# A change to a kernel

A Trainium2 kernel in raw Bass. Each change is traced through the code before it is run; then its result is given, and at the end why.

## The inputs

From the reference program:

~~~python
kernel_name = 'mk_recurrent_d2_jaxref_r8_4ca49e'
~~~

The reference program's inputs, by name, type and shape:

~~~text
L0_attn_x: float32 [2, 1024, 256]
L0_attn_W_Q: float32 [256, 256]
L0_attn_W_K: float32 [128, 256]
L0_attn_W_V: float32 [128, 256]
L0_attn_W_O: float32 [256, 256]
L0_ffn_lut: float32 [16]
L0_ffn_gate_idx: int32 [688, 256]
L0_ffn_up_idx: int32 [688, 256]
L0_ffn_down_idx: int32 [256, 688]
L1_attn_Wx: float32 [256, 256]
L1_attn_Ww: float32 [256, 256]
L1_attn_bw: float32 [256]
L1_attn_Wk: float32 [256, 256]
L1_attn_Wv: float32 [256, 256]
L1_attn_Wr: float32 [256, 256]
L1_attn_Wout: float32 [256, 256]
L1_attn_gamma: float32 [256]
L1_attn_beta: float32 [256]
L1_ffn_gate_w: float32 [8, 256]
L1_ffn_expert_gate: float32 [8, 176, 256]
L1_ffn_expert_up: float32 [8, 176, 256]
L1_ffn_expert_down: float32 [8, 256, 176]
L1_ffn_shared_gate: float32 [352, 256]
L1_ffn_shared_up: float32 [352, 256]
L1_ffn_shared_down: float32 [256, 352]
~~~

## The kernel

This version passes the check below. Parts that the changes do not touch are left out, as marked.

~~~python
from contextlib import ExitStack
import concourse.bass as bass
from concourse import mybir
F32 = mybir.dt.float32
F32R = mybir.dt.float32r
BF16 = mybir.dt.bfloat16
I32 = mybir.dt.int32
U32 = mybir.dt.uint32
ALU = mybir.AluOpType
ACT = mybir.ActivationFunctionType
AX_X = mybir.AxisListType.X
AX_XY = mybir.AxisListType.XY
P = 128
B, S, E = 2, 1024, 256
T = B * S
NT = T // P
KC = E // P
BLK = 512
NB = T // BLK
TPB = BLK // P
HEADS, G, HD = 16, 2, 16
KV = HEADS // G
HALF = HD // 2
NPART = 2
HI, LO = range(NPART)
Q_SLOTS = (HI, HI, LO)
K_SLOTS = (LO, HI, HI)
NROW = len(Q_SLOTS) * HD
NAUG = NROW + NPART
HEAD_ROWS = 64
# ... lines 31 to 33 left out
LUT = 16
# ... lines 35 to 38 left out
GUW = 2 * FULL + HALF_P + REST
# ... lines 40 to 46 left out
WN = NE * EW + SW
NXR_EARLY, NXR = 4, 10
XW = E + 4
NTL = (2 * T + NE * (P - 1)) // P
class Mem:
    pass
def parts(n, size):
    return [(i, min(size, n - i)) for i in range(0, n, size)]
def program(nc, a):
    with ExitStack() as ctx:
        m = Mem()
        off = [16512]
        def at(name, shape, dt, offset):
            return nc.alloc_sbuf_tensor_at(name, shape, dt, offset=offset)
        def sem(name):
            return ctx.enter_context(nc.semaphore(name))
        def front_sem(name):
            m.front.append(nc.alloc_semaphore(name))
            return m.front[-1]
        m.front = []
        m.front_sem = front_sem
        m.at, m.sem = at, sem
        m.psum = ctx.enter_context(nc.psum_tensor("psum", [P, 8, BLK], F32))
        m.bank = [m.psum[:, i, :] for i in range(8)]
        base = 16512
        m.x = at("x_tok", [P, NT, E], F32, base)
        m.base = base + NT * E * 4
        b = m.base
        m.xTh = at("xTh", [P, KC, T], F32R, b)
        m.xTl = at("xTl", [P, KC, T], F32R, b + KC * T * 4)
        b += 2 * KC * T * 4
        m.ident = at("ident", [P, P], F32, b)
        m.rstd0 = at("rstd", [P, NT], F32, b + 512)
        m.mv = at("mv", [P, NT, 2], F32, b + 640)
        b += 1024
# ... lines 82 to 88 stand in the diff
        m.y_rows = nc.dram_tensor("y_rows", (2 * T + NTL * P, E), F32, kind="Internal").ap()
        m.rec_rows = nc.dram_tensor("rec_rows", (B * KV, G * S), F32, kind="Internal").ap()
        qkv_stage(nc, m, a)
        attention_stage(nc, m, a)
        ffn_stage(nc, m, a)
        time_mix_scales(nc, m)
        time_mix_in_stage(nc, m, a)
        nc.clear_and_free_semaphores(m.front)
        nc.all_engine_barrier()
        time_mix_stage(nc, m, a)
        experts_stage(nc, m, a)
def qkv_stage(nc, m, a):
    at, sem, bank = m.at, m.sem, m.bank
    b = m.l0
    m.VS = at("VS", [P, NT, KV, VW], F32, b); b += NT * KV * VW * 4
    m.wo = at("wo_raw", [P, KC, E], F32, b); b += KC * E * 4
    m.p0 = b
    NQ = E + 2 * P + P
    wraw = at("wqkv_raw", [P, KC, NQ], F32, b); b += KC * NQ * 4
    wh = at("wqkv_h", [P, KC, NQ], F32R, b); b += KC * NQ * 4
    wl = at("wqkv_l", [P, KC, NQ], F32R, b); b += KC * NQ * 4
    cos = at("cos", [P, S], F32, b); b += S * 4
    cosk = at("cosk", [P, S], F32, b); b += S * 4
    sin = at("sin", [P, S], F32, b); b += S * 4
    sink = at("sink", [P, S], F32, b); b += S * 4
    xn = at("xn", [P, 2, TPB, E], F32, b); b += 2 * TPB * E * 4
    prod = at("rope_prod", [P, 6, BLK], F32, b); b += 6 * BLK * 4
    m.rot_at = b
    rot = at("rotated", [P, 2, BLK], F32, b); b += 3 * BLK * 4
    st = at("bn_st", [P, NT, 6], F32, b); b += NT * 6 * 4
    ve = at("var_eps", [P, NT], F32, b); b += NT * 4
    nmean = at("minus_mean", [P, NT], F32, b); b += NT * 4
    shift = at("minus_mean_rstd", [P, NT], F32, b); b += NT * 4
    mhalf = at("minus_half", [P, TPB], F32, b); b += 32
    assert b <= nc.sbuf_usable_end, b
    m.qkv_end = b
    local = m.front_sem
# ... lines 126 to 132 left out
    prod_q, prod_k, rot_ready, part_hi, part_lo = (
        local(n) for n in ("prod_q", "prod_k", "rot_ready", "part_hi", "part_lo"))
    kd_ready, kd_hi, kd_lo = local("kd_ready"), local("kd_hi"), local("kd_lo")
    m.kd_out = kd_out = local("kd_out")
# ... lines 137 to 145 left out
    part_at = m.part_at = m.qk_at - 2 * 3 * NPART * BLK * 4
    assert b <= part_at, b
    part = at("part", [P, 2, 3, NPART, BLK], F32R, part_at)
    krot = [at("k_rotated0", [P, BLK], F32, m.rot_at + 2 * BLK * 4), at("k_rotated1", [P, BLK], F32, m.p0)]
    kd = at("k_diff", [P, BLK], F32, m.p0 + BLK * 4)
    kdl = at("k_diff_l", [P, BLK], F32R, m.p0 + BLK * 4)
    kdh = at("k_diff_h", [P, BLK], F32R, m.qkv_end)
    assert 2 * BLK * 4 <= KC * NQ * 4
    LOADS = m.LOADS = 2 * G
    def load_qk(queue, n, heads=range(G)):
        bb, kv = divmod(n, KV)
        q = n % NQK
        if n >= NQK:
            queue.wait_ge(m.s_ps, (n - NQK + 1) * (S // P) * (G * S // BLK))
        seq = slice(bb * S, (bb + 1) * S)
        for g in heads:
            rows = slice(g * HEAD_ROWS, g * HEAD_ROWS + NROW)
            queue.dma_start(m.KS[q][rows, :].bitcast(F32),
                            m.k_rows[kv * HD:(kv + 1) * HD, :, seq].rearrange("r s t -> (r s) t")).then_inc(m.qk_in[q], 16)
            queue.dma_start(m.QS[q][rows, :].bitcast(F32),
                            m.q_rows[(kv * G + g) * HALF:(kv * G + g + 1) * HALF, :, :, seq]
                            .rearrange("d u s t -> (d u s) t")).then_inc(m.qk_in[q], 16)
    m.load_qk = load_qk
    wh_ready = sem("wh_ready")
    OUTS = m.OUTS = 3 * NPART
    V_BANK = (0, 1, 2, 3)
    TURN_BANK = (0, 2, 2, 0)
    Q_AT = {HI: slice(0, 2), LO: slice(2, 3)}
    K_AT = {LO: slice(0, 1), HI: slice(1, 3)}
    def block_out(sp, tb):
        cols = slice(tb * BLK, (tb + 1) * BLK)
        for i in range(NPART):
            for u in range(3):
                if i == 0:
                    sp.wait_ge(part_hi, 3 * tb + u + 1)
                else:
                    sp.wait_ge(part_lo, 3 * tb + u + 1)
                if u < 2:
                    dst = m.q_rows[:, u, Q_AT[i], cols]
                else:
                    dst = m.k_rows[:, K_AT[i], cols]
                src = part[:, tb % 2, u, i, :].bitcast(F32).unsqueeze(1).broadcast_to([P, dst.shape[1], BLK])
# ... lines 188 to 211 stand in the diff
        for u in range(3):
            act.wait_ge(rot_ready, 3 * tb + u + 1)
            if tb >= 2:
                act.wait_ge(part_out[tb % 2], 16 * OUTS * (tb // 2))
            nc.scalar.activation(part[:, tb % 2, u, 0, :], rotated(tb, u), ACT.Copy).then_inc(part_hi, 1)
    def take_v(act, tb):
        act.wait_ge(v_ps, tb + 1)
        act.wait_ge(const_ready, 2)
        for i in range(TPB):
            nc.scalar.activation(m.VS[:, tb * TPB + i, :, 0:HD],
                                 bank[V_BANK[tb]][:, i * P:(i + 1) * P].rearrange("p (k d) -> p k d", k=KV),
                                 ACT.Copy).then_inc(v_out, 1)
    def low_parts(pool, tb):
        for u in range(3):
            pool.wait_ge(part_hi, 3 * tb + u + 1)
            nc.gpsimd.tensor_tensor(part[:, tb % 2, u, 1, :], rotated(tb, u), part[:, tb % 2, u, 0, :],
                                    ALU.subtract).then_inc(part_lo, 1)
    def rope(dve, tb):
        pos = slice((tb % (S // BLK)) * BLK, (tb % (S // BLK) + 1) * BLK)
        if tb == 0:
            dve.wait_ge(tab_in, 64)
        if tb >= 1:
            dve.wait_ge(rot_ready, 3 * tb)
        dve.wait_ge(q_ps, tb + 1)
        nc.vector.tensor_tensor(prod[:, 0, :], bank[4][:], cos[:, pos], ALU.mult).then_inc(prod_q, 1)
        nc.vector.tensor_tensor(prod[:, 1, :], bank[5][:], sin[:, pos], ALU.mult).then_inc(prod_q, 1)
        nc.vector.tensor_tensor(prod[:, 2, :], bank[5][:], cos[:, pos], ALU.mult).then_inc(prod_q, 1)
        nc.vector.tensor_tensor(prod[:, 3, :], bank[4][:], sin[:, pos], ALU.mult).then_inc(prod_q, 1)
        dve.wait_ge(k_ps, tb + 1)
        nc.vector.tensor_tensor(prod[:, 4, :], bank[6][:], cosk[:, pos], ALU.mult).then_inc(prod_k, 1)
        nc.vector.tensor_tensor(prod[:, 5, :], bank[7][:], sink[:, pos], ALU.mult).then_inc(prod_k, 1)
        if tb >= 1:
            dve.wait_ge(part_lo, 3 * tb)
        dve.wait_ge(prod_q, 4 * tb + 4)
        nc.vector.tensor_tensor(rot[:, 0, :], prod[:, 0, :], prod[:, 1, :], ALU.subtract).then_inc(rot_ready, 1)
        nc.vector.tensor_tensor(rot[:, 1, :], prod[:, 2, :], prod[:, 3, :], ALU.add).then_inc(rot_ready, 1)
        dve.wait_ge(prod_k, 2 * tb + 2)
        if tb >= NB // 2:
            dve.wait_ge(kd_ready, 1)
        nc.vector.tensor_tensor(krot[tb % 2][:], prod[:, 4, :], prod[:, 5, :], ALU.add).then_inc(rot_ready, 1)
    m.block_out, m.part_lo = block_out, part_lo
    m.v_out, m.prod_q, m.prod_k = v_out, prod_q, prod_k
# ... lines 254 to 256 left out
                         a["x"].rearrange("(n p) f -> p n f", p=P)[:, g * TPB:(g + 1) * TPB, :]).then_inc(x_in[g], 16)
        sp.dma_start(cos[:], a["cos"]).then_inc(tab_in, 16)
        sp.dma_start(sin[:], a["sin"]).then_inc(tab_in, 16)
        sp.dma_start(cosk[:], a["cosk"]).then_inc(tab_in, 16)
        sp.dma_start(sink[:], a["sink"]).then_inc(tab_in, 16)
        sp.dma_start(m.wo[:], a["wo"].rearrange("(c p) n -> p c n", p=P)).then_inc(m.wo_in, 16)
        for tb in range(S // BLK):
            block_out(sp, tb)
    def project_scalar(act):
        act.dma_start(m.ident[:], a["ident"]).then_inc(id_in, 16)
        act.dma_start(wraw[:], a["wqkv"].rearrange("(c p) n -> p c n", p=P)).then_inc(w_in, 16)
        act.wait_ge(w_in, 16)
        nc.scalar.activation(wh[:], wraw[:], ACT.Copy).then_inc(wh_ready, 1)
        def take_xt(g):
            for kc in range(KC):
                act.wait_ge(xt_ps, g * KC + kc + 1)
                nc.scalar.activation(m.xTh[:, kc, g * BLK:(g + 1) * BLK], bank[TURN_BANK[g] + kc][:],
                                     ACT.Copy).then_inc(xt_hi, 1)
        def scale(g):
            act.wait_ge(shift_ready, g + 1)
            if g >= 2:
                act.wait_ge(xt_ps, KC * (g - 1))
            for i in range(TPB):
                n = g * TPB + i
                nc.scalar.activation(xn[:, g % 2, i, :], m.x[:, n, :], ACT.Identity, bias=shift[:, n:n + 1],
                                     scale=m.rstd0[:, n:n + 1]).then_inc(xn_ready, 1)
        scale(0)
        scale(1)
        take_xt(0)
        take_xt(1)
        scale(2)
        scale(3)
        take_v(act, 0)
        cut(act, 0)
        take_xt(2)
# ... lines 292 to 298 stand in the diff
        m.load_qk(act, 0, (1,))
        cut(act, 2)
        act.wait_ge(kd_out, 32)
        m.load_diff(act, 0)
        take_v(act, 2)
        take_v(act, 3)
        cut(act, 3)
    def project_gpsimd(pool):
        def inverse(g):
            pool.wait_ge(const_ready, 1)
            pool.wait_ge(var_ready, 2 * (g + 1))
            nc.gpsimd.tensor_tensor(m.rstd0[:, g * TPB:(g + 1) * TPB], ve[:, g * TPB:(g + 1) * TPB], mhalf[:],
                                    ALU.pow).then_inc(rstd_ready, 1)
            pool.wait_ge(rstd_ready, g + 1)
            nc.gpsimd.tensor_tensor(shift[:, g * TPB:(g + 1) * TPB], nmean[:, g * TPB:(g + 1) * TPB],
                                    m.rstd0[:, g * TPB:(g + 1) * TPB], ALU.mult).then_inc(shift_ready, 1)
        nc.gpsimd.memset(mhalf[:], -0.5).then_inc(const_ready, 1)
        nc.gpsimd.memset(m.VS[:], 1.0).then_inc(const_ready, 1)
        for i in range(NQK - 1):
            nc.gpsimd.memset(m.KS[i][:].bitcast(F32), 1.0).then_inc(ones_ready, 1)
        inverse(0)
        pool.wait_ge(wh_ready, 1)
        nc.gpsimd.tensor_tensor(wl[:], wraw[:], wh[:], ALU.subtract).then_inc(w_ready, 1)
        inverse(1)
# ... lines 323 to 333 stand in the diff
            for i in range(g * TPB, (g + 1) * TPB):
                nc.vector.bn_stats(st[:, i, :], m.x[:, i, :]).then_inc(stats, 1)
            dve.wait_ge(stats, (2 * g + 1) * TPB)
            for i in range(g * TPB, (g + 1) * TPB):
                nc.vector.bn_aggr(m.mv[:, i, :], st[:, i, :]).then_inc(stats, 1)
            dve.wait_ge(stats, (2 * g + 2) * TPB)
            nc.vector.tensor_scalar(nmean[:, g * TPB:(g + 1) * TPB], m.mv[:, g * TPB:(g + 1) * TPB, 0], -1.0, None,
                                    ALU.mult).then_inc(var_ready, 1)
            nc.vector.tensor_scalar(ve[:, g * TPB:(g + 1) * TPB], m.mv[:, g * TPB:(g + 1) * TPB, 1], EPS, None,
                                    ALU.add).then_inc(var_ready, 1)
        def low(g):
            for kc in range(KC):
                dve.wait_ge(xt_hi, g * KC + kc + 1)
                cols = slice(g * BLK, (g + 1) * BLK)
                nc.vector.tensor_tensor(m.xTl[:, kc, cols], bank[TURN_BANK[g] + kc][:], m.xTh[:, kc, cols],
                                        ALU.subtract).then_inc(xt_lo, 1)
        statistics(0)
        statistics(1)
        low(0)
        statistics(2)
        low(1)
        statistics(3)
        rope(dve, 0)
        rope(dve, 1)
        low(2)
        low(3)
        rope(dve, 2)
        rope(dve, 3)
    def project_tensor(pe):
        pe.wait_ge(id_in, 16)
        def turn(g):
            pe.wait_ge(xn_ready, TPB * (g + 1))
            for kc in range(KC):
                if g == 2:
                    pe.wait_ge(xt_lo, KC + kc + 1)
# ... lines 369 to 374 left out
        def project_qk(tb):
# ... lines 376 to 379 left out
            for j in range(4):
                if tb >= 1 and j == 0:
                    pe.wait_ge(prod_q, 4 * tb)
                if tb >= 1 and j == 2:
                    pe.wait_ge(prod_k, 2 * tb)
# ... lines 385 to 412 left out
def three(nc, out, operands, start=True, stop=True):
    n = len(operands)
    for i, (lh, ll, rh, rl) in enumerate(operands):
        nc.tensor.matmul(out, ll, rh, start=start and i == 0, stop=False)
        nc.tensor.matmul(out, lh, rl, start=False, stop=False)
        mm = nc.tensor.matmul(out, lh, rh, start=False, stop=stop and i == n - 1)
    return mm
def attention_stage(nc, m, a):
    at, sem, bank = m.at, m.sem, m.bank
    NG = B * KV
    NTT = S // P
    NJ = G * S // BLK
    NST = G * S // P
    b = m.p0
    QS, KS, qk_in, load_qk = m.QS, m.KS, m.qk_in, m.load_qk
    wtmp = at("lut_tmp", [P, 2, m.PIECE], F32, b); b += 2 * m.PIECE * 4
    LAG = 2
    NPT = LAG * NJ + 2
    pt = at("probs_t", [P, NPT, BLK], F32, b); b += NPT * BLK * 4
    m.probs_end = b
    b = m.p0 + 34304
    osb = at("o_sb", [P, 2, BLK], F32, b); b += 2 * BLK * 4
    m.ctxT = at("ctxT", [P, KC, T], F32, b); b += KC * T * 4
    m.after_ctx = b
    rec = at("rec_b", [P, 2, S], F32, b); b += 2 * S * 4
    mx = at("row_max", [P, 2, 32], F32, b); b += 2 * 32 * 4
    mT = at("row_max_t", [P, 32], F32, b); b += 32 * 4
    mres = at("max_res", [P, 1, 32], F32, b); b += 32 * 4
    mpt = at("max_parts", [P, NPART, 32], F32R, b); b += NPART * 32 * 4
    den = at("den", [P, NST], F32, b); b += NST * 4
    rden = at("rden", [P, NST], F32, b); b += NST * 4
    m.p1 = b = max(b, m.qkv_end)
    NLUT, NPIECE, PIECE = m.NLUT, m.NPIECE, m.PIECE
    idx = at("lut_idx", [P, NLUT], I32, b)
    down_at = b + KC * GUW * 4
    m.fh = at("ffn_h", [P, NLUT], F32R, b); b += NLUT * 4
    wsum_at = b
    wsum = at("lut_sum", [P, NLUT], F32, b)
    m.fl = at("ffn_l", [P, NLUT], F32R, b); b += NLUT * 4
# ... lines 452 to 464 stand in the diff
    max_ps, max_done, mt_done, mp_done, mp_out, m_in = (
        m.front_sem(n) for n in ("max_ps", "max_done", "mt_done", "mp_done", "mp_out", "m_in"))
    m.s_ps = sem("s_ps")
    s_ps, p_ready, pv_done, o_done = m.s_ps, sem("p_ready"), sem("pv_done"), sem("o_done")
    o_out, den_out, den_in, rden_ready, rden_out, rec_in, norm_done = (
# ... lines 470 to 476 stand in the diff
    AHEAD = 10
    def paired(n, t):
        return (2, 3, 0, 1) if (n + 1) * NST + AHEAD + G * t < NG * NST else (2, 0, 3, 1)
    FIRST, PLAIN = NST + AHEAD, 4
# ... lines 481 to 502 stand in the diff
    def ring(i):
        return SP[i % 3]
    def leave(sp, n):
        bb, kv = divmod(n, KV)
        sp.wait_ge(o_done, n + 1)
        ct, r = kv // 4, kv % 4 * G * HD
        sp.dma_start(m.den_rows[n].rearrange("(j s) -> j s", j=NJ),
                     osb[HD:P:32, n % 2, :]).then_inc(den_out, 16)
        for j in range(NJ):
            g, half = divmod(j, NJ // G)
            sp.dma_start(m.ctxT[r + g * HD:r + (g + 1) * HD, ct,
                                bb * S + half * BLK:bb * S + (half + 1) * BLK],
                         osb[32 * j:32 * j + HD, n % 2, :]).then_inc(o_out, 16)
        sp.wait_ge(den_out, 16 * (n + 1))
        if n >= 1:
            sp.wait_ge(rden_ready, n)
        sp.dma_start(den[:], m.den_rows[n].rearrange("(p c) -> p c", p=P)).then_inc(den_in, 16)
    def spread(sp, n):
        bb, kv = divmod(n, KV)
        r = kv % 4 * G * HD
        sp.wait_ge(rden_ready, n + 1)
        if n >= 1:
            sp.wait_ge(rec_in, 16 * G * n)
        sp.dma_start(m.rec_rows[n].rearrange("(p c) -> p c", p=P), rden[:]).then_inc(rden_out, 16)
        sp.wait_ge(rden_out, 16 * (n + 1))
        if n >= 8:
            sp.wait_ge(norm_done, n // 4 - 1)
        for g in range(G):
            sp.dma_start(rec[r + g * HD:r + (g + 1) * HD, (n // 4) % 2, :],
                         m.rec_rows[n, g * S:(g + 1) * S].rearrange("(o s) -> o s", o=1)
                         .broadcast_to([HD, S])).then_inc(rec_in, 16)
    def normalize(pool, c):
        bb, ct = divmod(c, KC)
        pool.wait_ge(o_out, 16 * NJ * 4 * (c + 1))
        pool.wait_ge(rec_in, 16 * G * 4 * (c + 1))
        v = m.ctxT[:, ct, bb * S:(bb + 1) * S]
        nc.gpsimd.tensor_tensor(v, v, rec[:, c % 2, :], ALU.mult).then_inc(norm_done, 1)
    def take_o(act, n):
        act.wait_ge(pv_done, NTT * NJ * (n + 1))
        if n >= 2:
            act.wait_ge(o_out, 16 * NJ * (n - 1))
            act.wait_ge(den_out, 16 * (n - 1))
        nc.scalar.activation(osb[:, n % 2, :], OB[:], ACT.Copy).then_inc(o_done, 1)
    def invert(dve, n):
        dve.wait_ge(den_in, 16 * (n + 1))
        if n >= 1:
            dve.wait_ge(rden_out, 16 * n)
        nc.vector.reciprocal(rden[:], den[:]).then_inc(rden_ready, 1)
    m.leave, m.spread, m.normalize, m.invert, m.NG = leave, spread, normalize, invert, NG
    m.norm_done = norm_done
    m.f_hi, m.f_lo, m.lut_add, m.wsum = f_hi, f_lo, lut_add, wsum
    def place_max(queue, n):
        queue.wait_ge(mp_done, NPART * (n + 1))
        for q in range(4):
            queue.dma_start(m.m_rows[n].rearrange("i (c q s) -> q c i s", q=4, s=32)[q],
                            mpt[32 * q:32 * q + NST, :, :].bitcast(F32)).then_inc(mp_out, 16)
        queue.wait_ge(mp_out, 64 * (n + 1))
        for g in range(G):
            queue.dma_start(QS[n % NQK][g * HEAD_ROWS + NROW:g * HEAD_ROWS + NAUG, :].bitcast(F32),
                            m.m_rows[n, :, g * S:(g + 1) * S]).then_inc(m_in, 16)
    def attend_sync(sp):
        m.project_sync(sp)
# ... lines 565 to 571 stand in the diff
        load_diff(sp, 1)
        load_qk(sp, 2)
# ... lines 574 to 582 stand in the diff
        for n in range(NG):
            if n == 0:
# ... lines 585 to 591 stand in the diff
                leave(sp, n - 1)
            if n == 1:
# ... lines 594 to 601 stand in the diff
                spread(sp, n - 1)
    def look_add(pool, k):
        c, v = divmod(k, LUT)
        if v == 0:
            return
        slot = c * (LUT - 1) + v - 1
        pool.wait_ge(lut_prod, k + 1)
        if slot >= 1:
            pool.wait_ge(lut_add, slot)
        w = wsum[:, c * PIECE:(c + 1) * PIECE]
        nc.gpsimd.tensor_tensor(w, w, wtmp[:, slot % 2, :], ALU.add).then_inc(lut_add, 1)
    def low_part(pool, c):
        cols = slice(c * PIECE, (c + 1) * PIECE)
        if c == 0:
            pool.wait_ge(f_hi, 1)
            nc.gpsimd.tensor_tensor(m.wol[:], m.wo[:], m.woh[:], ALU.subtract).then_inc(f_lo, 1)
        pool.wait_ge(f_hi, c + 2)
        nc.gpsimd.tensor_tensor(m.fl[:, cols], wsum[:, cols], m.fh[:, cols], ALU.subtract).then_inc(f_lo, 1)
    def max_parts(pool, n):
        pool.wait_ge(mt_done, n + 1)
        nc.gpsimd.tensor_scalar(mres[:, 0, :], mT[:], -1.0, None, ALU.mult).then_inc(mres_done, 1)
        pool.wait_ge(mres_done, n + 1)
        if n >= 1:
            pool.wait_ge(mp_out, 64 * n)
        nc.gpsimd.tensor_copy(mpt[:, 0, :], mres[:, 0, :]).then_inc(mp_done, 1)
        pool.wait_ge(mp_done, NPART * n + 1)
        nc.gpsimd.tensor_tensor(mpt[:, 1, :], mres[:, 0, :], mpt[:, 0, :], ALU.subtract).then_inc(mp_done, 1)
    def attend_gpsimd(pool):
        m.project_gpsimd(pool)
        max_parts(pool, 0)
        for n in range(NG):
            for k in range(4 * n, 4 * n + 4 if n < NG - 2 else LUT * NPIECE if n == NG - 2 else 0):
                look_add(pool, k)
                if n + 1 < NG and k == 4 * n + 1:
                    max_parts(pool, n + 1)
            if n % 4 == 1 and n > 4:
                low_part(pool, n // 4 - 1)
                normalize(pool, n // 4 - 1)
    def take_high(act, c):
        cols = slice(c * PIECE, (c + 1) * PIECE)
        act.wait_ge(lut_add, (c + 1) * (LUT - 1))
        nc.scalar.activation(m.fh[:, cols], wsum[:, cols], ACT.Copy).then_inc(f_hi, 1)
    def part_above(act, k):
# ... lines 645 to 657 stand in the diff
                    act.wait_ge(m.wo_in, 16)
                    nc.scalar.activation(m.woh[:], m.wo[:], ACT.Copy).then_inc(f_hi, 1)
                else:
                    take_high(act, n // 4 - 1)
            for i in range(NTT * NJ):
                k = n * NTT * NJ + i
                if i == LAG * NJ - 1 and n >= 1:
                    take_o(act, n - 1)
                act.wait_ge(s_ps, k + 1)
                if k >= NPT:
                    act.wait_ge(pv_done, k - NPT + 1)
                if n == NG - 1 and i == NTT * NJ // 2:
# ... lines 670 to 678 stand in the diff
        dve.wait_ge(mx_zero, 1)
        def row_max(n, i):
            k = n * NST + i
            dve.wait_ge(max_ps, k + 1)
            if i == 0 and n >= 2:
                dve.wait_ge(mt_done, n - 1)
# ... lines 685 to 692 stand in the diff
                nc.vector.tensor_reduce(out, m.psum[:, j:j + 2, :], AX_XY, ALU.max).then_inc(max_done, 1)
        def turn_max(n):
            dve.wait_ge(max_done, NST * (n + 1))
            if n == 0:
                dve.wait_ge(m.part_lo, 3 * NB)
            if n >= 1:
                dve.wait_ge(mres_done, n)
            nc.vector.transpose(mT[:], mx[:, n % 2, :]).then_inc(mt_done, 1)
        def look_up(k):
            c, v = divmod(k, LUT)
            cols = slice(c * PIECE, (c + 1) * PIECE)
            if k == 0:
                dve.wait_ge(lut_in, 16)
                dve.wait_ge(idx_in, 16)
                dve.wait_ge(max_done, FIRST)
# ... lines 708 to 715 stand in the diff
                                    lut[:, v:v + 1], ALU.is_equal, ALU.mult).then_inc(lut_prod, 1)
        for i in range(NST + AHEAD):
            row_max(i // NST, i % NST)
            if i == NST - 1:
                turn_max(0)
        for n in range(NG):
            for i in range(NST):
                k = (n + 1) * NST + AHEAD + i
                if k < NG * NST:
                    row_max(k // NST, k % NST)
                    if k % NST == NST - 1:
                        turn_max(k // NST)
                if i == 12 and n >= 1:
                    invert(dve, n - 1)
                if n < NG - 2 and i % 4 == 0:
                    look_up(4 * n + i // 4)
                elif n == NG - 2 and i % 2 == 1:
                    look_up(4 * n + i // 2)
        last = slice((NPIECE - 1) * PIECE, NLUT)
        dve.wait_ge(f_hi, NPIECE + 1)
        nc.vector.tensor_tensor(m.fl[:, last], wsum[:, last], m.fh[:, last], ALU.subtract).then_inc(f_lo, 1)
    def attend_tensor(pe):
        m.project_tensor(pe)
        pe.wait_ge(m.ones_ready, NQK)
        def rows(g, n):
            return slice(g * HEAD_ROWS, g * HEAD_ROWS + n)
        def maximum(k, h):
            if k >= NG * NST:
                return
            n, i = divmod(k, NST)
            if i == 0 and h == 0:
                pe.wait_ge(qk_in[n % NQK], 16 * m.LOADS * (n // NQK + 1))
            back = 4 if k < FIRST else 2
            if k >= back and h == 0:
                pe.wait_ge(max_done, k - back + 1)
            if k == 1 and h == 0:
                pe.wait_ge(m.v_out, NT)
            if k == 2 and h == 0:
                pe.wait_ge(m.prod_q, 4 * NB)
                pe.wait_ge(m.prod_k, 2 * NB)
# ... lines 756 to 764 stand in the diff
                mm.then_inc(max_ps, 1)
        def scores(n, t, i):
            k = (n * NTT + t) * NJ + i
            g, half = divmod(paired(n, t)[i], NJ // G)
            if t == 0 and i == 0:
                pe.wait_ge(m_in, 16 * G * (n + 1))
            if k >= 3:
                pe.wait_ge(p_ready, k - 2)
            nc.tensor.matmul(ring(k)[:], KS[n % NQK][rows(g, NAUG), t * P:(t + 1) * P],
                             QS[n % NQK][rows(g, NAUG), half * BLK:(half + 1) * BLK],
                             start=True, stop=True).then_inc(s_ps, 1)
        def weigh(n, t):
            bb, kv = divmod(n, KV)
            for i in range(NJ):
                k = (n * NTT + t) * NJ + i
                j = paired(n, t)[i]
                pe.wait_ge(p_ready, k + 1)
                if t == 0 and i == 0 and n >= 1:
                    pe.wait_ge(o_done, n)
                nc.tensor.matmul(OB[32 * j:32 * (j + 1), :], m.VS[:, bb * NTT + t, kv, :], pt[:, k % NPT, :],
                                 start=(t == 0), stop=(t == NTT - 1)).then_inc(pv_done, 1)
        fh = m.fh[:, 0:KC * GUW].rearrange("p (c n) -> p c n", c=KC)
        fl = m.fl[:, 0:KC * GUW].rearrange("p (c n) -> p c n", c=KC)
        first = slice(0, BLK)
        def up_two(j):
            c, r = divmod(j, 6)
            w, r = divmod(r, 3)
            if j == 0:
                pe.wait_ge(f_hi, NPIECE)
                pe.wait_ge(f_lo, NPIECE)
                pe.wait_ge(max_done, NG * NST)
            cols = slice(w * FULL + c * P, w * FULL + (c + 1) * P)
            for i in (2 * r, 2 * r + 1):
                kc, term = divmod(i, 3)
                lhs = fl if term == 0 else fh
# ... lines 800 to 804 left out
        for k in range(FIRST):
            maximum(k, 0)
            maximum(k, 1)
        for n in range(NG):
            for t in range(NTT):
                k = (n + 1) * NST + AHEAD + G * t
# ... lines 811 to 822 left out
                early = n * NTT + t - (NG * NTT - 6 * NEARLY)
                if early >= 0:
                    up_two(early)
        for t in range(NTT - LAG, NTT):
            weigh(NG - 1, t)
    m.attend_sync, m.attend_gpsimd, m.attend_scalar, m.attend_vector, m.attend_tensor = (
        attend_sync, attend_gpsimd, attend_scalar, attend_vector, attend_tensor)
    m.take_o, m.pv_done, m.PV_ALL = take_o, pv_done, NG * NTT * NJ
def ffn_stage(nc, m, a):
    at, sem, bank = m.at, m.sem, m.bank
# ... lines 833 to 844 left out
    b = max(b, m.probs_end)
    sg = at("f_silu", [P, 2, BLK], F32, b); b += 2 * BLK * 4
    m.xb = at("x_norm2", [P, NT, E], F32, m.after_ctx - KC * T * 4)
    assert b <= m.after_ctx - KC * T * 4
    zero = at("zero_rows", [P, E], F32, b); b += E * 4
    unused = at("unused_marks", [P, NTL, 4], F32, b); b += NTL * 16
    assert b <= m.after_ctx - KC * T * 4
# ... lines 852 to 856 left out
    assert b <= m.p1
# ... lines 858 to 871 left out
    assert b <= nc.sbuf_usable_end, b
# ... lines 873 to 908 left out
    def ffn_sync(sp):
        m.attend_sync(sp)
        m.leave(sp, m.NG - 1)
        m.spread(sp, m.NG - 1)
        sp.wait_ge(m.f_lo, m.NPIECE + 1)
        for j, n in enumerate(("wx_t", "ww", "wk", "wr", "wv", "wout")):
            sp.dma_start(raw[:, j, :, :], a[n].rearrange("(c p) n -> p c n", p=P)).then_inc(w_in, 16)
        sp.dma_start(m.ident1[:], a["ident"]).then_inc(c_in, 16)
        for j, n in enumerate(("gamma", "beta", "bw")):
# ... lines 918 to 930 left out
    def ffn_gpsimd(pool):
        m.attend_gpsimd(pool)
        m.normalize(pool, m.NG // 4 - 1)
# ... lines 934 to 939 left out
    def ffn_scalar(act):
# ... lines 941 to 945 left out
        for tb in range(NB):
            for c, (i0, n) in enumerate(pieces):
# ... lines 948 to 954 left out
                if k == 0:
                    m.take_o(act, m.NG - 1)
# ... lines 957 to 976 left out
    def ffn_vector(dve):
# ... lines 978 to 983 left out
        for tb in range(NB):
            for c, (i0, n) in enumerate(pieces):
# ... lines 986 to 988 left out
                if k == 2:
                    m.invert(dve, m.NG - 1)
# ... lines 991 to 1026 left out
    def ffn_tensor(pe):
        m.attend_tensor(pe)
        def slot_free(tb, c):
            q = tb * NQ + c - 2
            if q >= 0:
                t0, c0 = divmod(q, NQ)
# ... lines 1033 to 1087 left out
        for tb in range(NB):
# ... lines 1089 to 1135 left out
LH, LD = 4, 64
NCH = 2 * B
# ... lines 1138 to 1145 left out
def group(t, g):
    bb, ct = divmod(g, KC)
    return t[:, ct, bb * S:(bb + 1) * S]
def time_mix_scales(nc, m):
    at, sem = m.at, m.sem
# ... lines 1151 to 1238 left out
def time_mix_in_stage(nc, m, a):
    at, sem, bank = m.at, m.sem, m.bank
# ... lines 1241 to 1245 left out
    assert b <= m.l0 + 2 * KC * T * 4
    b = m.p3
    yh = at("y_h", [P, KC, T], F32R, b); b += KC * T * 4
    assert b <= m.after_ctx - KC * T * 4
# ... lines 1250 to 1255 left out
    assert b <= (nc.sbuf_usable_end - WN * 4) // 32 * 32 - 9 * NT * NE * 4
    b = (nc.sbuf_usable_end - WN * 4) // 32 * 32
    xt = at("x_norm_t", [P, KC, BLK], F32, b); b += KC * BLK * 4
    assert b <= m.w1
# ... lines 1260 to 1265 left out
    before = at("before", [P, P + NE], F32, b); b += (P + NE) * 4
# ... lines 1267 to 1276 left out
    assert b <= m.w1 + 6 * KC * E * 4
# ... lines 1278 to 1281 left out
    assert b <= m.wout_at
# ... lines 1283 to 1292 left out
    assert b <= nc.sbuf_usable_end, b
# ... lines 1294 to 1352 left out
    ITEMS = [("w", 0), ("k", 0), ("r", 0), ("w", 1), ("k", 1), ("r", 1), ("v", 0), ("v", 1)]
    NIT = len(ITEMS)
    RING = 5
    def taken_by(kind):
        return "act" if kind in "wr" else "dve"
# ... lines 1358 to 1363 left out
    def take(eng, k, tb):
        kind, i = ITEMS[k % NIT]
        cols = slice(tb * BLK, (tb + 1) * BLK)
        eng.wait_ge(pr_ps, k + 1)
        if kind == "w":
            nc.scalar.activation(m.D[:, i, cols], rbank(k), ACT.Sigmoid, bias=nbw[:, i:i + 1],
                                 scale=-1.0).then_inc(act_out, 1)
        elif kind == "r":
            nc.scalar.activation(m.R[:, i, cols], rbank(k), ACT.Sigmoid).then_inc(act_out, 1)
        elif kind == "k":
# ... lines 1374 to 1377 left out
    with nc.Block() as block:
# ... lines 1379 to 1612 left out
        def _(pe):
# ... lines 1614 to 1662 left out
            def project(g, first, end):
# ... lines 1664 to 1667 left out
                for i, (kind, c) in enumerate(ITEMS[first:end], first):
# ... lines 1669 to 1671 left out
                    if kind == "v":
# ... lines 1673 to 1677 left out
                    else:
                        w = "wkr".index(kind)
# ... lines 1680 to 1709 left out
def time_mix_stage(nc, m, a):
    at, sem, bank = m.at, m.sem, m.bank
# ... lines 1712 to 1723 left out
    assert b <= m.rt_at, b
# ... lines 1725 to 1788 left out
    def take_y(act, g):
        act.wait_ge(ty_ps, g + 1)
        bb, ct = divmod(g, KC)
        nc.scalar.activation(yh[:, ct, bb * S:(bb + 1) * S], m.psum[:, 2 * (g % 2):2 * (g % 2) + 2, :]
                             .rearrange("p b c -> p (b c)"), ACT.Copy).then_inc(tyh_done, 1)
    def mix_scalar(act):
# ... lines 1795 to 1812 left out
        for g in range(NCH):
            act.wait_ge(r_done, NCH + g + 1)
            for h in range(NH):
                rows = slice(h * LD, (h + 1) * LD)
                nc.scalar.activation(R2[g][rows, h, :], group(m.R, g)[rows, :], ACT.Copy).then_inc(r2_in, 1)
# ... lines 1818 to 1824 left out
        for g in range(NCH):
            act.wait_ge(r_done, SMALL * NCH + g + 1)
            for h in range(NH):
                rows = slice(h * LD, (h + 1) * LD)
                nc.scalar.activation(group(m.R, g)[rows, :], R2[g][rows, h, :], ACT.Copy).then_inc(r_back, 1)
# ... lines 1830 to 1889 left out
    def low_y(dve, g):
        dve.wait_ge(tyh_done, g + 1)
        dve.wait_ge(kt_ps, NCH)
        bb, ct = divmod(g, KC)
        v = slice(bb * S, (bb + 1) * S)
# ... lines 1895 to 1978 left out
    def mix_tensor(pe):
# ... lines 1980 to 2026 left out
        def update(g):
            bb, ct = divmod(g, KC)
# ... lines 2029 to 2031 left out
            for c in range(NC - 1):
                for h in range(NH):
                    ch = slice(h * LD, (h + 1) * LD)
                    mm = nc.tensor.matmul(bank[6 + g % 2][ch, c * LD:(c + 1) * LD], kT[g % 2][:, c, ch],
                                          m.V[:, bb * NC + c, ct * P + h * LD:ct * P + (h + 1) * LD],
                                          start=True, stop=True)
            mm.then_inc(u_ps, 1)
        def output(g):
            bb, ct = divmod(g, KC)
# ... lines 2041 to 2045 left out
            for c in range(NC):
                for h in range(NH):
                    nc.tensor.matmul(out(c, h), m.V[:, bb * NC + c, ct * P + h * LD:ct * P + (h + 1) * LD],
# ... lines 2049 to 2110 left out
def experts_stage(nc, m, a):
    at, sem, bank = m.at, m.sem, m.bank
# ... lines 2113 to 2121 left out
    assert b <= m.p3
    wh, wl = m.wh, m.wl
    y = at("y_token", [P, 2, NT, E], F32, m.p3)
    assert 2 * NT * E <= NE * EW
# ... lines 2126 to 2132 left out
    own, first_choice, other_choice, w1, w2, wt, idf = (at(n, [P, NTL], F32, b + 160 * i) for i, n in enumerate(names))
    b += 7 * 160
    ids = at("ids", [P, NTL], U32, b); b += 160
    assert b <= m.raw_at
# ... lines 2137 to 2171 left out
    assert NTL % AT_ONCE == 0
    LAST = (NB - 1) * TPB
    PIECES = [(tb * TPB, (tb + 1) * TPB) for tb in range(NB - 1)] + [(LAST, LAST + 2), (LAST + 2, NT)]
    with nc.Block() as block:
        @block.sync
        def _(sp):
# ... lines 2178 to 2189 left out
            for tb in range(NB):
                for c in range(2):
                    rows = slice(c * T + tb * BLK, c * T + (tb + 1) * BLK)
                    sp.dma_start(y[:, c, tb * TPB:(tb + 1) * TPB, :], m.y_rows[rows, :].rearrange("(n p) f -> p n f", p=P)
                                 ).then_inc(y_in[tb], 16)
            for i, (first, end) in enumerate(PIECES):
# ... lines 2196 to 2418 left out
        def _(pe):
            m.mix_tensor(pe)
            def slot_free(q):
                if q >= 2:
                    tb, i = divmod(q - 2, NQ)
# ... lines 2424 to 2523 left out
def kernel(**inputs):
# ... lines 2525 to 2528 left out
    def rows(*arrays):
        return np.concatenate(arrays, 0)
# ... lines 2531 to 2533 left out
    k_rows, k_rows_turned = ([((u + turn) % 2 * HALF + d) * KV + kv for kv in range(KV) for d in range(HALF)
                              for u in range(2)] for turn in range(2))
    v_rows = [d * KV + kv for kv in range(KV) for d in range(HD)]
    freq = np.float32(1.0) / np.float32(10000.0) ** (np.arange(HALF, dtype=np.float32) * np.float32(2.0) / np.float32(HD))
# ... lines 2538 to 2540 left out
    cos_k, sin_k = (np.tile(np.repeat(t[:HALF], 2, 0), (KV, 1)) for t in (cos, sin))
    sin_k.reshape(KV, HALF, 2, S)[:, :, 0] *= -1
# ... lines 2543 to 2549 left out
    def no_entry(v, n):
        return np.full((n, v.shape[1]), LUT, v.dtype)
    down_idx, gate_idx, up_idx = i["L0_ffn_down_idx"].T, i["L0_ffn_gate_idx"], i["L0_ffn_up_idx"]
    rest = rows(down_idx[FULL:], no_entry(down_idx, HALF_P - REST))
    def by_part(w, n):
        return rows(w, gap(w, n * P - w.shape[0])).reshape(n, P, w.shape[1]).transpose(1, 0, 2).reshape(P, n * w.shape[1])
    def twice(w):
        rest = rows(w[P:], gap(w, HALF_P - ER))
        return rows(w[:P], rest, rest)
    pieces = []
    for gate, up, down in [(*(i[f"L1_ffn_expert_{n}"][e] for n in ("gate", "up", "down")),) for e in range(NE)] + [
            (i["L1_ffn_shared_gate"], i["L1_ffn_shared_up"], i["L1_ffn_shared_down"])]:
        down = twice(down.T) if down.shape[1] == EI else down.T
        pieces += [by_part(rows(gate, up).T, KC), by_part(down, (down.shape[0] + P - 1) // P)]
    experts_w = np.concatenate(pieces, 1)
    upto = np.arange(NE)[:, None] >= np.arange(NE)[None, :]
    tri8 = np.tile(rows(upto, upto & ~np.eye(NE, dtype=bool)).astype(np.float32).reshape(1, -1) * P, (P, 1))
    p = np.arange(P)
    tile, expert = p // NE, p % NE
    before = np.concatenate([(tile[:, None] < tile[None, :]) & (expert[:, None] == expert[None, :]),
                             expert[:, None] == np.arange(NE)[None, :]], 1).astype(np.float32)
# ... lines 2571 to 2575 left out
    arrays = dict(
        x=i["L0_attn_x"].reshape(T, E), ident=np.eye(P, dtype=np.float32),
        wqkv=rows(i["L0_attn_W_Q"][q_rows], i["L0_attn_W_K"][k_rows], i["L0_attn_W_K"][k_rows_turned],
                  i["L0_attn_W_V"][v_rows]).T,
        cos=cos, sin=sin, cosk=cos_k, sink=sin_k, wo=i["L0_attn_W_O"].T, lut=i["L0_ffn_lut"],
        gu_idx=rows(gate_idx[:FULL], up_idx[:FULL], gate_idx[FULL:], no_entry(gate_idx, HALF_P - REST), up_idx[FULL:]).T,
        down_idx=rows(down_idx[:FULL], rest, rest),
# ... lines 2583 to 2591 left out
    a = {n: nc.dram_tensor(n, v.shape, mybir.dt.from_np(v.dtype), kind="ExternalInput").ap()
         for n, v in arrays.items()}
    a["out"] = nc.dram_tensor("out", (T, E), F32, kind="ExternalOutput").ap()
    program(nc, a)
    result = run_bass_kernel_spmd(nc, [arrays], core_ids=[0])
    return result.results[0]["out"].reshape(B, S, E)
~~~

## The check

Each version is built for the chip and then run in the instruction-level simulator with its race detector on. The run must end, and the outputs must be finite and agree with the reference within bounds. A version can fail by a data race, a semaphore race, a deadlock, NaN or inf, wrong values, a read of memory that it has not written, or a refusal by the build. The simulator fills memory that was never written with NaN and refuses most reads of bytes that still belong to an earlier tile.

## Change 1, to the kernel above

~~~diff
--- before.py
+++ after.py
@@ -82,7 +82,7 @@
         m.l0 = b
         m.q_rows = nc.dram_tensor("q_rows", (HEADS * HALF, 2, len(Q_SLOTS), T), F32, kind="Internal").ap()
         m.k_rows = nc.dram_tensor("k_rows", (KV * HD, len(K_SLOTS), T), F32, kind="Internal").ap()
-        m.kd_rows = nc.dram_tensor("kd_rows", (KV * HD, len(K_SLOTS), B * BLK), F32, kind="Internal").ap()
+        m.kd_rows = nc.dram_tensor("kd_rows", (KV * HD, len(K_SLOTS), BLK), F32, kind="Internal").ap()
         m.m_rows = nc.dram_tensor("m_rows", (B * KV, NPART, G * S), F32, kind="Internal").ap()
         m.den_rows = nc.dram_tensor("den_rows", (B * KV, G * S), F32, kind="Internal").ap()
         m.x_rows = nc.dram_tensor("x_rows", (NTL * P, XW), F32, kind="Internal").ap()
@@ -188,24 +188,20 @@
                 sp.dma_start(dst, src).then_inc(part_out[tb % 2], 16)
     def rotated(tb, u):
         return rot[:, u, :] if u < 2 else krot[tb % 2][:]
-    def difference(pool, bb):
-        pool.wait_ge(rot_ready, 6 * bb + 6)
-        if bb >= 1:
-            pool.wait_ge(kd_out, 32 * bb)
+    def difference(pool):
+        pool.wait_ge(rot_ready, 6)
         nc.gpsimd.tensor_tensor(kd[:], krot[0][:], krot[1][:], ALU.subtract).then_inc(kd_ready, 1)
-    def difference_high(act, bb):
-        act.wait_ge(kd_ready, bb + 1)
-        if bb >= 1:
-            act.wait_ge(kd_out, 32 * bb)
+    def difference_high(act):
+        act.wait_ge(kd_ready, 1)
         nc.scalar.activation(kdh[:], kd[:], ACT.Copy).then_inc(kd_hi, 1)
-    def difference_low(pool, bb):
-        pool.wait_ge(kd_hi, bb + 1)
+    def difference_low(pool):
+        pool.wait_ge(kd_hi, 1)
         nc.gpsimd.tensor_tensor(kdl[:], kd[:], kdh[:], ALU.subtract).then_inc(kd_lo, 1)
-    def difference_out(sp, bb):
-        sp.wait_ge(kd_hi, bb + 1)
-        sp.wait_ge(kd_lo, bb + 1)
+    def difference_out(sp):
+        sp.wait_ge(kd_hi, 1)
+        sp.wait_ge(kd_lo, 1)
         for i, src in ((HI, kdh), (LO, kdl)):
-            dst = m.kd_rows[:, K_AT[i], bb * BLK:(bb + 1) * BLK]
+            dst = m.kd_rows[:, K_AT[i], :]
             sp.dma_start(dst, src[:].bitcast(F32).unsqueeze(1).broadcast_to([P, dst.shape[1], BLK])).then_inc(kd_out, 16)
     m.difference_out, m.difference_high = difference_out, difference_high
     def cut(act, tb):
@@ -292,7 +288,7 @@
         take_v(act, 1)
         cut(act, 1)
         take_xt(3)
-        difference_high(act, 0)
+        difference_high(act)
         for i in range(2):
             act.wait_ge(part_out[i], 16 * OUTS)
         act.wait_ge(ones_ready, NQK)
@@ -323,11 +319,11 @@
         inverse(2)
         inverse(3)
         nc.gpsimd.memset(m.KS[NQK - 1][:].bitcast(F32), 1.0).then_inc(ones_ready, 1)
-        for bb in range(B):
-            for tb in (2 * bb, 2 * bb + 1):
-                low_parts(pool, tb)
-            difference(pool, bb)
-            difference_low(pool, bb)
+        for tb in range(NB):
+            low_parts(pool, tb)
+            if tb == 1:
+                difference(pool)
+                difference_low(pool)
     def project_vector(dve):
         def statistics(g):
             dve.wait_ge(x_in[g], 16)
@@ -452,13 +448,12 @@
     m.woh = at("wo_h", [P, KC, E], F32R, b); b += KC * E * 4
     m.wol = at("wo_l", [P, KC, E], F32R, b); b += KC * E * 4
     m.w1 = b
-    KD = [at(f"KD{i}", [P, BLK], F32R, o) for i, o in enumerate((down_at, down_at + BLK * 4, m.probs_end, b))]
-    b += BLK * 4
-    lut = at("lut", [P, LUT], F32, m.probs_end + 2 * BLK * 4)
+    KD = [at(f"KD{i}", [P, BLK], F32R, down_at + i * BLK * 4) for i in range(2)]
+    lut = at("lut", [P, LUT], F32, m.probs_end + BLK * 4)
     assert b <= m.qk_at, b
     relus = [at(f"relu{i}", [P, BLK], F32, o) for i, o in enumerate(
-        (m.probs_end + BLK * 4, down_at + 2 * BLK * 4, wsum_at, wsum_at + BLK * 4))]
-    assert m.probs_end + 2 * BLK * 4 + LUT * 4 <= m.p0 + 34304 and wsum_at + 2 * BLK * 4 <= m.part_at
+        (m.probs_end, down_at + 2 * BLK * 4, wsum_at, wsum_at + BLK * 4))]
+    assert m.probs_end + BLK * 4 + LUT * 4 <= m.p0 + 34304 and wsum_at + 2 * BLK * 4 <= m.part_at
     lut_in, idx_in, lut_prod, lut_add, f_hi, f_lo = (
         sem(n) for n in ("lut_in", "idx_in", "lut_prod", "lut_add", "f_hi", "f_lo"))
     mx_zero = sem("mx_zero")
@@ -470,7 +465,7 @@
         sem(n) for n in ("o_out", "den_out", "den_in", "rden_ready", "rden_out", "rec_in", "norm_done"))
     mres_done = sem("mres_done")
     relu_done = m.front_sem("relu_done")
-    kd_in = [m.front_sem(f"kd_in{i}") for i in range(4)]
+    kd_in = [m.front_sem(f"kd_in{i}") for i in range(2)]
     gu_ps = m.gu_ps = sem("gu_ps")
     NEARLY = 2
     m.NEARLY = NEARLY
@@ -481,22 +476,11 @@
     def pair(k):
         return 2 * (k % 4) if k < FIRST else 2 * (k % 2)
     def by_relu(k):
-        return PLAIN <= k < FIRST or k % 4 == 3 and k >= FIRST
-    def relu_number(k):
-        return k - PLAIN if k < FIRST else FIRST - PLAIN + (k - FIRST) // 4
-    def diff_tile(n):
-        return n if n < 2 else 2 + n % 2
+        return PLAIN <= k < FIRST
     def load_diff(queue, n):
-        bb, kv = divmod(n, KV)
-        q = diff_tile(n)
-        if n == 2:
-            queue.wait_ge(m.prod_k, 2 * NB)
-        if n >= 4:
-            queue.wait_ge(max_done, (n - 1) * NST)
-        for g in range(G) if n < 2 else (1,):
-            queue.dma_start(KD[q][g * HEAD_ROWS:g * HEAD_ROWS + NROW, :].bitcast(F32),
-                         m.kd_rows[kv * HD:(kv + 1) * HD, :, bb * BLK:(bb + 1) * BLK].rearrange("r s t -> (r s) t")
-                         ).then_inc(kd_in[q], 16)
+        for g in range(G):
+            queue.dma_start(KD[n][g * HEAD_ROWS:g * HEAD_ROWS + NROW, :].bitcast(F32),
+                            m.kd_rows[n * HD:(n + 1) * HD, :, :].rearrange("r s t -> (r s) t")).then_inc(kd_in[n], 16)
     m.load_diff = load_diff
     SP = bank[4:7]
     OB = bank[7]
@@ -565,7 +549,7 @@
         for i in range(2):
             sp.wait_ge(m.part_out[i], 16 * m.OUTS)
         sp.wait_ge(m.ones_ready, NQK)
-        m.difference_out(sp, 0)
+        m.difference_out(sp)
         load_qk(sp, 0, (0,))
         load_qk(sp, 1)
         sp.wait_ge(m.kd_out, 32)
@@ -574,9 +558,7 @@
         sp.dma_start(lut[:], a["lut"].rearrange("(o s) -> o s", o=1).broadcast_to([P, LUT])).then_inc(lut_in, 16)
         sp.dma_start(idx[:, 0:KC * GUW].rearrange("p (c n) -> p c n", c=KC),
                      a["gu_idx"].rearrange("(c p) n -> p c n", p=P)).then_inc(idx_in, 16)
-        load_diff(sp, 2)
         place_max(sp, 0)
-        m.difference_out(sp, 1)
         load_qk(sp, NQK - 1)
         for tb in range(NB // 2, NB):
             m.block_out(sp, tb)
@@ -585,7 +567,6 @@
                 place_max(sp, 1)
                 for i in range(2):
                     sp.wait_ge(m.part_out[i], 16 * m.OUTS * NB // 2)
-                load_diff(sp, 3)
             if n >= 1:
                 if n + NQK - 1 < NG:
                     load_qk(sp, n + NQK - 1)
@@ -594,8 +575,6 @@
                 sp.wait_ge(max_done, 2 * NST)
                 sp.dma_start(idx[:, KC * GUW:].rearrange("p (c n) -> p c n", c=NI),
                              a["down_idx"].rearrange("(c p) n -> p c n", p=P)).then_inc(idx_in, 16)
-            if 2 <= n < NG - 2:
-                load_diff(sp, n + 2)
             if 1 <= n < NG - 1:
                 place_max(sp, n + 1)
             if n >= 1:
@@ -645,13 +624,11 @@
         act.wait_ge(max_ps, k + 1)
         if k == PLAIN:
             act.wait_ge(m.prod_k, 2 * NB)
-        nc.scalar.activation(relus[k % 4 if k < FIRST else 0][:], bank[pair(k)], ACT.Relu).then_inc(relu_done, 1)
+        nc.scalar.activation(relus[k % 4][:], bank[pair(k)], ACT.Relu).then_inc(relu_done, 1)
     def attend_scalar(act):
         m.project_scalar(act)
         for k in range(PLAIN, FIRST):
             part_above(act, k)
-            if k == NST - 1:
-                m.difference_high(act, 1)
         for n in range(NG):
             if n == 2 or n >= 5 and n % 4 == 1:
                 if n == 2:
@@ -670,9 +647,6 @@
                     take_high(act, NPIECE - 1)
                 nc.scalar.activation(pt[:, k % NPT, :], ring(k)[:], ACT.Exp,
                                      scale=float(E) ** -0.5).then_inc(p_ready, 1)
-                unit = (n + 1) * NST + AHEAD + G * (i // NJ) + 1
-                if i % NJ == 1 and unit < NG * NST and by_relu(unit):
-                    part_above(act, unit)
     def attend_vector(dve):
         m.project_vector(dve)
         nc.vector.memset(mx[:], 0.0).then_inc(mx_zero, 1)
@@ -685,8 +659,8 @@
             col = i % G * NTT + i // G
             out, j = mx[:, n % 2, col:col + 1], pair(k)
             if by_relu(k):
-                dve.wait_ge(relu_done, relu_number(k) + 1)
-                above = relus[k % 4 if k < FIRST else 0]
+                dve.wait_ge(relu_done, k - PLAIN + 1)
+                above = relus[k % 4]
                 nc.vector.tensor_tensor_reduce(above[:], bank[j + 1], above[:], 1.0, LOWEST, ALU.add, ALU.max,
                                                out).then_inc(max_done, 1)
             else:
@@ -708,8 +682,6 @@
             if (c + 1) * PIECE > KC * GUW and v == 0:
                 dve.wait_ge(idx_in, 32)
             slot = c * (LUT - 1) + v - 1
-            if k == 1:
-                dve.wait_ge(m.kd_out, 64)
             if v >= 1 and slot >= 2:
                 dve.wait_ge(lut_add, slot - 1)
             nc.vector.tensor_scalar(wsum[:, cols] if v == 0 else wtmp[:, slot % 2, :], idx[:, cols], float(v),
@@ -756,9 +728,8 @@
             st, g = divmod(i, G)
             keys = KS[n % NQK][rows(g, NROW), h * BLK:(h + 1) * BLK]
             if by_relu(k) and h == 0:
-                q = diff_tile(n)
-                pe.wait_ge(kd_in[q], 32 if n < 2 else 16 * (n // 2))
-                keys = KD[q][rows(g, NROW), :]
+                pe.wait_ge(kd_in[n], 16 * G)
+                keys = KD[n][rows(g, NROW), :]
             mm = nc.tensor.matmul(bank[pair(k) + h], QS[n % NQK][rows(g, NROW), st * P:(st + 1) * P], keys,
                                   start=True, stop=True)
             if h == 1:
~~~

### Trace

1. Hunks, in order.
- `kd_rows` shrinks from `B * BLK` to `BLK` columns.
- `difference*` lose `bb` and the waits `kd_out, 32 * bb`.
- ScalarE calls `difference_high(act)` once.
- GpSimd runs `low_parts` for four blocks, with the difference only at `tb == 1`.
- Tiles: `KD` goes from 4 tiles to 2 at `down_at`; `lut` moves from `probs_end + 2 * BLK * 4` to `probs_end + BLK * 4`; `relus[0]` moves from `probs_end + BLK * 4` to `probs_end`.
- `kd_in` has 2 semaphores; `by_relu` is true only for 4 <= k < FIRST; `load_diff` loses its waits.
- Sync loses `load_diff(sp, 2)`, `difference_out(sp, 1)`, `load_diff(sp, 3)` and the loop's loads.
- ScalarE loses the steady-state `part_above`; VectorE loses `relu_number` and the wait `m.kd_out, 64`; TensorE waits `kd_in[n]` for 16 * G.

2. Constants. NST = 2*1024/128 = 16, NJ = 4, FIRST = 16 + 10 = 26, NG = 16. The relu units are k = 4..25, so n is 0 or 1. `KD[n]` and `kd_in[n]` stay in range. `kd_rows[n * HD:(n + 1) * HD, :, :]` reads 16 rows x 3 x 512, as 48 rows, which matches NROW = 48. Shapes agree.

3. Does the count of `kd_in` match? `load_diff` issues G = 2 DMAs of 16 on `kd_in[n]`, and TensorE waits `16 * G` = 32. Unit 0 is loaded by the ScalarE queue and unit 1 by sync, each after `kd_out` 32. `kd_out` now ends at 32, and the remaining waits ask for 32. The removed wait for 64 went with its producer. This closes.

4. Relu ring. `part_above(k)` writes `relus[k % 4]` after `max_ps` k+1. VectorE waits `relu_done, k - PLAIN + 1`; at k = 4 that is 1, at k = 25 it is 22, and 22 increments exist. For reuse, TensorE's unit k waits `max_done, k - 4 + 1`, so unit k-4 has been reduced before `max_ps` reaches k+1. For k >= 26 the plain reduce reads both banks, with TensorE waiting `max_done, k - 1`. This closes.

5. Does dropping `kd_out, 64` at k == 1 expose `wtmp` at `p0`? It lies over `krot[1]` (`p0`) and `kd`/`kdl` (`p0 + 2048`). VectorE passed `part_lo, 3 * NB` = 12 in `turn_max(0)`, so every GpSimd read of `krot[1]` is done, and each of those followed its `part_hi`. `kdl` was read out before `kd_out` 32; the KD loads follow that wait, TensorE's units wait `kd_in`, and VectorE saw `max_done` 26 from those units. Closed by `dve.wait_ge(max_done, FIRST)`. `krot[0]` and `krot[1]` are rewritten by blocks 2 and 3 only after `kd_ready, 1`, which covers the difference's reads.

6. The moved tiles need addresses. From `m.p0`: NQ = 256 + 256 + 128 = 640, so `wraw`, `wh` and `wl` take 5120 bytes each and end at 15360. Then 4096 bytes each: `cos` 15360..19456, `cosk` ..23552, `sin` ..27648, `sink` 27648..31744. `xn` follows at 31744, with slot 0 up to 35840.

7. `probs_end` = p0 + 8*PIECE + NPT*2048. NPT = 2*4 + 2 = 10, giving p0 + 8*PIECE + 20480. The definition of PIECE is left out, so can it be bounded? The `look_up` calls run k = 0..63 (0..55 from n < 14, 56..63 at n = 14), and GpSimd runs `LUT * NPIECE`, so NPIECE = 4. `idx[:, KC * GUW:]` is split as `(c n)` with c = NI and filled from `down_idx`, so NLUT = KC*GUW + NI*256.
`look_up` pairs whole `wtmp` pieces with `idx[:, cols]`, which gives NLUT = 4*PIECE. Taking HALF_P = 64 (half of P by its name, since the rests are stacked twice to fill a P block), GUW = 2*FULL + 64 + REST and NI = FULL/128 + 1. Then NLUT = 6*FULL + 384 + 2*REST, so PIECE = 1.5*FULL + 96 + REST/2, with REST at most 64.

8. Fix the range by the passing code's own assertion: `m.probs_end + 2 * BLK * 4 + LUT * 4 <= m.p0 + 34304` gives 8*PIECE <= 9664, so PIECE <= 1208. FULL = 768 gives at least 1248, which is excluded. FULL = 640 gives 1056..1088; smaller FULL gives at most 896. The old `lut` began at p0 + 24576 + 8*PIECE: for FULL = 640, p0 + 33024..33280, inside `xn` slot 0. The new `lut` begins at p0 + 22528 + 8*PIECE: p0 + 30976..31232, inside `sink`. A smaller FULL puts it lower, still within the rotary tables. Reaching `xn` would need PIECE >= 1152, which no multiple of 128 for FULL gives under the bound.

9. `relus[0]` at `probs_end` now also lies over `sink`, about p0 + 29000..31200. Its first writer is `part_above(4)`, which runs `act.wait_ge(m.prod_k, 2 * NB)`. That is 8, raised by the last `sink` product, so the write comes after all table reads. Closed by that line.

10. Is the `lut` DMA held the same way? Sync's order before it is printed: `block_out` for tb 0 and 1, `part_out` waits at `16 * m.OUTS`, `ones_ready`, `difference_out` (kd_hi 1, kd_lo 1), `load_qk(sp, 0, (0,))`, `load_qk(sp, 1)`, `kd_out` 32, `load_diff(sp, 1)`, `load_qk(sp, 2)`, then `sp.dma_start(lut[:], ...)`. NQK is 4, since `load_qk(sp, NQK - 1)` comes later as the next unit, so `load_qk(sp, 2)` waits for nothing.

11. What do those waits say about VectorE? `part_out` covers blocks 0 and 1; `kd_hi` and `kd_lo` go back to `kd_ready`, which waited `rot_ready, 6`, again blocks 0 and 1. `ones_ready` comes from GpSimd memsets. Nothing carries `prod_k` beyond block 1.
Block 3 on VectorE runs `nc.vector.tensor_tensor(prod[:, 5, :], bank[7][:], sink[:, pos], ALU.mult)` with pos = 512..1024, bytes p0 + 29696..31744. With PIECE in 1056..1088 the 64 bytes of `lut` start at column 832..896 of `sink`, inside that read. No semaphore orders the two.

12. Why the old address was safe: `xn` slot 0 is last read by TensorE's turn of g = 2. ScalarE's `take_xt(2)` waited for that (`xt_ps`) before `cut(act, 1)`, and `part_out` for block 1 descends from that cut. The old `load_diff(sp, 2)` did carry a `prod_k, 2 * NB` wait, but it stood after the `lut` DMA.

13. Does the skill allow another order? The Trainium skill's "Trainium Architecture" page says engines run independently and synchronize only through semaphores, so the sync queue's DMA has no order against VectorE's product. If the write lands first, 16 columns of `sink` are wrong on every partition; if later, it is still unordered.

14. Remaining places: `KD` at `down_at` is overwritten by the second `idx` load only after `max_done, 2 * NST` = 32, past unit 25. `relus[2]` and `relus[3]` over `wsum` are done by `max_done, FIRST`. Space only shrinks.

15. Weighing: semaphore counts, the relu ring and the shapes close. The one fault is the moved `lut`, whose DMA write meets block 3's read of `sink` with no wait between. It rests on a PIECE derived from printed lines, the definition itself being left out. The forecast is a data race in SBUF.

Verdict before the run: it fails with a data race (chance of passing: 17 in 100).

### Result

The version failed with a data race.

~~~text
RaceCondition: Single-core race (core 0)
WRITE(lut_105) without proper synchronization with prior op READ(sink_63) which is DVE instruction #81, but this WRITE is only synchronized with DVE instructions through #62. The current op is SDMA packets on HWDGE queue of SP (qSPDynamicHW) engines 0,1,2,3,4,5,6,7,8,9,10,11,12,13,14,15 (#35 on engine 0).
Prior Instruction I-3295 : DVE TensorTensor out=[dt.float32@rope_prod_65_set+2560:[[3072, 128], [1, 512]]] in=[dt.float32@psum_set+3584:[[4096, 128], [1, 512]], dt.float32@sink_63_set+512:[[1024, 128], [1, 512]]] op=AluOpType.mult  update:S[prod_k]++1
Current Instruction I-243 :  SP DMACopy out=[dt.float32@lut_105_set:[[16, 128], [1, 16]]] in=[dt.float32@lut_set:[[0, 128], [1, 16]]] queue=qSPDynamicHW mode=Copy oob_is_err=True cce_op=AluOpType.bypass single_packet=False ant_dge_precooked=True  update:S[lut_in]+=16
~~~

## Trying a fix

Steps 10 and 11 found this: the `lut` write on the SP queue meets DVE instruction #81, the read of `sink`'s second half, while sync is ordered only through #62. Sync must wait for all `2 * NB` increments of `m.prod_k` before that DMA; the new address can stay.

~~~diff
--- before.py
+++ after.py
@@ -556,4 +556,5 @@
         load_diff(sp, 1)
         load_qk(sp, 2)
+        sp.wait_ge(m.prod_k, 2 * NB)
         sp.dma_start(lut[:], a["lut"].rearrange("(o s) -> o s", o=1).broadcast_to([P, LUT])).then_inc(lut_in, 16)
         sp.dma_start(idx[:, 0:KC * GUW].rearrange("p (c n) -> p c n", c=KC),
~~~

The eighth `prod_k` increment comes from the last `sink` product, so the DMA now follows every read of that table. The risk is a deadlock, but blocks 2 and 3 need only `part_out` of blocks 0 and 1 and `kd_out`, which sync issues earlier. The passing version waited for the same count two DMAs later. A second race hidden by the first remains possible; a pass is likely. Chance of passing: 90 in 100.

The patched version passed the check.

The run confirms that the wait closes the race and does not deadlock; the patched version was not run on a chip. It cures the fault. It gives up the overlap of the `lut` and `idx` loads with block 3's products, although `idx` needs no such wait; wait and `lut` load could instead stand after it (not run). "need only" is false: `statistics(2)` also waits for `x_in[2]`, likewise issued earlier. The argument against a deadlock also rests on TensorE lines that are left out; the run settles it.

## Why change 1 failed

The rule: a write may reuse SBUF bytes only once it is ordered, directly or through a chain of waits, after every earlier access of those bytes, reads and writes alike. Before the change `lut` likely lay in `xn` slot 0, whose last reader was ordered through `take_xt(2)`, `cut(act, 1)` and `part_out`.

A chip could be harmed too: engines synchronize only through semaphores, so the DMA can land first and corrupt 16 columns of `sink` (not run).

The trace in hindsight. The forecast was right. Steps 10 and 11 decided it, and both hold. Steps 7 and 8 rested on left-out definitions of PIECE, FULL and HALF_P, and step 10 inferred NQK = 4; the reported overlap settles that `lut` reaches the second half of `sink`, though not the exact columns 832..896.

To carry over. When a tile at a hand-set offset moves, add up which older tiles now lie beneath it, find the last reads and writes of the shared bytes on every engine, and check that the new tile's first write is ordered after all of them, not only after an earlier block's.
